# A change to a kernel

A Trainium2 kernel in raw Bass. Each change is traced through the code before it is run; then its result is given, and at the end why.

## The inputs

From the reference program:

~~~python
kernel_name = 'mk_prb_d2_jaxref_r4_139f95'
~~~

The reference program's inputs, by name, type and shape:

~~~text
L0_attn_x: float32 [4, 1024, 256]
L0_attn_W_qkv: float32 [256, 768]
L0_attn_b_qkv: float32 [768]
L0_attn_W_out: float32 [256, 256]
L0_attn_b_out: float32 [256]
L0_ffn_Wq: float32 [256, 256]
L0_ffn_routers: float32 [255, 256]
L0_ffn_leaf_keys: float32 [256, 256]
L0_ffn_leaf_values: float32 [256, 256]
L0_ffn_Wout_w: float32 [256, 256]
L0_ffn_Wout_b: float32 [256]
L1_attn_W_kqv: float32 [256, 768]
L1_attn_b_kqv: float32 [768]
L1_attn_W_o: float32 [256, 256]
L1_attn_b_o: float32 [256]
L1_ffn_router_w: float32 [256, 8]
L1_ffn_gate_w: float32 [8, 256, 256]
L1_ffn_up_w: float32 [8, 256, 256]
L1_ffn_down_w: float32 [8, 256, 256]
L1_ffn_shared_gate_w: float32 [256, 512]
L1_ffn_shared_up_w: float32 [256, 512]
L1_ffn_shared_down_w: float32 [512, 256]
~~~

## The kernel

This version passes the check below. Parts that the changes do not touch are left out, as marked.

~~~python
from contextlib import ExitStack
import concourse.bass as bass
from concourse import mybir
F32 = mybir.dt.float32
BF16 = mybir.dt.bfloat16
F32R = mybir.dt.float32r
ACT = mybir.ActivationFunctionType
ALU = mybir.AluOpType
AX = mybir.AxisListType
P = 128
B, T, D = 4, 1024, 256
N = B * T
NT = N // P
TB = T // P
KD = D // P
H, DK = 16, 16
NODE = 255
DEPTH = 8
E, ES = 8, 2
EA = E + ES
FF = 256
C = 512
NC_ = T // C
EPS = 1e-5
SCALE = 1.0 / DK ** 0.5
NEG = -1.0e30
LOWEST = -3.0e38
HP = 8
G4 = 4
NG = H // G4
PAIRS = [(0, 0), (0, 1), (1, 0), (1, 1), (0, 2), (2, 0)]
ROWS = len(PAIRS) * DK
ROWS_M = ROWS + 3
class Steps:
    def __init__(self, eng, sem):
        self.eng, self.sem, self.at, self.n, self.outer = eng, sem, 0, 0, []
    def did(self, instruction):
        instruction.then_inc(self.sem, 1)
        self.n += 1
        self.eng.wait_ge(self.sem, self.at + self.n)
    def enter(self, i, per):
        self.outer.append((self.at, self.n))
        self.at, self.n = self.at + self.n + i * per, 0
    def leave(self, count, per):
        assert self.n == per, (self.n, per)
        self.at, self.n = self.outer.pop()
        self.n += count * per
def spread(main, other):
    merged, k = [], 0
    for i, item in enumerate(main):
        merged.append(item)
        upto = len(other) * (i + 1) // len(main)
        merged += other[k:upto]
        k = upto
    return merged
steps = [(qc, kt) for qc in range(NC_) for kt in range(4 * (qc + 1))]
units = [(hh, i, part) for half in range(2) for hh in range(G4) for i in range(4 * half, 4 * half + 4)
         for part in range(1 + half)]
NS_, NU = len(steps), len(units)
AT = NU // 8
ALONE = NU // 2
AHEAD = NU // 4
KQ_ORDER = [0, 2, 1, 3]
NV = NC_ * EA
NQ = 2 * NV
def outputs(first, end):
    return [(e, 0, j - lag) for j in range(first, end + 1) for e, lag in (("O1", 0), ("O3", 1), ("O2", 0), ("O4", 1))
            if first <= j - lag < end]
def attention_order():
    def both_halves(kind, g):
        return [(kind, g, 0), (kind, g, 1)]
    first = NU // 3
    order = [("A", 0, u) for u in range(first)] + [("N", 0, 0), ("NT", 0, 0)]
    order += [("A", 0, u) for u in range(first, ALONE)] + [("R", 0, 0)]
    early = outputs(0, TB // 2)
    pending = None
    for g in range(NG):
        todo = [("A", g + 1, u) for u in range(NU)] if 0 < g < NG - 1 else []
        if g == 0:
            todo = [("A", 0, u) for u in range(ALONE, NU)]
        order += [("S0", g, 0), ("S1", g, 0)]
        transpose = []
        for t in range(NS_):
            found, todo = todo[:AT], todo[AT:]
            if found and not todo and found[0][1] > g:
                found += both_halves("N", g + 1)
            turn = g == 0 and t == 3
            more = t + 1 < NS_ and not turn
            order += found[0:2] + [("S0", g, t + 1)] * more + found[2:3] + [("S1", g, t + 1)] * more
            order += found[3:4] + [("PV", g, t)] + found[4:]
            if pending:
                order.append(pending)
                pending = None
            order += transpose
            transpose = both_halves("NT", g + 1) if ("N", g + 1, 1) in found else []
            if g + 1 == NG and t >= 5:
                order += early[:3]
                del early[:3]
            if t + 1 == NS_ or steps[t + 1][0] != steps[t][0]:
                order.append(("CE", g, steps[t][0]))
                pending = ("CT", g, steps[t][0])
            if turn:
                todo = [("A", 1, u) for u in range(NU)]
                order += [("N", 0, 1), *todo[:2], ("NT", 0, 1), *todo[2:6], ("RT", 0, 0), *todo[6:AHEAD],
                          ("S0", 0, 4), ("S1", 0, 4)]
                todo = todo[AHEAD:]
            if g == 0 and t == 0:
                order.append(("STATS", 0, 0))
        order += transpose
    return order + early + [pending] + outputs(TB // 2, TB)
def tile_order():
    order = [(e, 0) for e in ("T0", "T1", "T1L", "T2", "T3")]
    for j in range(TB):
        back, more = j > 0, j + 1 < TB
        for e in ("H0", "H1", "K0", "H2", "T0", "K0L", "H3", "K1", "H4", "K1A", "T1", "H5", "T1L", "H6",
                  "T2", "H7", "H8", "T3", "H9", "H10"):
            if e[0] == "H":
                order.append((e, j))
            elif e[0] == "K" and back:
                order.append((e, j - 1))
            elif e[0] == "T" and more:
                order.append((e, j + 1))
    return order + [(e, TB - 1) for e in ("K0", "K0L", "K1", "K1A")]
def expert_order():
    order = []
    for q in range(NQ + 2):
        for e, lag in (("G", 0), ("X", 1), ("U", 0), ("D", 2), ("M", 0)):
            if 0 <= q - lag < NQ:
                order.append((e, q - lag))
    return order
ATTENTION, TILES, EXPERTS = attention_order(), tile_order(), expert_order()
BOTH = spread(EXPERTS, TILES)
USES = [e for e in TILES if e[0] in ("T1", "T2", "T3", "K0", "K1")]
TILE_USE = {e: n for n, e in enumerate(USES)}
LAST_READ = {"T1": "xlow_ready", "T2": "half_ready", "T3": "tanh_done", "K0": "clow_ready", "K1": "x2_done"}
OWN = [(HP, HP + (H - HP + 1) // 2), (HP + (H - HP + 1) // 2, H)]
SHARE = [(0, 3), (3, 6), (6, HP)]
def a_bank(g, u):
    if g == 0 and u < ALONE:
        return (0, 1, 3, 4, 5, 6)[u % 6], 5
    return u % 2, 1
def output_banks(u):
    if u <= TB // 2:
        return 0, 1, u
    return (0, 3)[u % 2], (1, 4)[u % 2], u - 1
def q_span(qc, kt):
    first = max(qc * C, kt * P)
    return first, (qc + 1) * C - first
def build(nc, x, w_qkv, b_qkv, w_out, b_out0, wq, routersT, leafT, woutT, wout_b, w_kqv, b_kqv, b_kq, w_o,
          b_o, router_w, w_gate, w_up, w_down, out):
    ctx = ExitStack()
    with ctx:
        def sb(name, shape, dt=F32):
            return ctx.enter_context(nc.sbuf_tensor(name, shape, dt))
        xs = sb("xs", [P, NT, D])
        wqkv_r = sb("wqkv_r", [P, 2, KD, 3 * D], F32R)
        rq_r = sb("rq_r", [P, 2, KD, D], F32R)
        wout_r = sb("wout_r", [P, 2, KD, D], F32R)
        lw_r = sb("lw_r", [P, 2, KD, D], F32R)
        wkqv_r = sb("wkqv_r", [P, 2, KD, 3 * D], F32R)
        wo_r = sb("wo_r", [P, 2, KD, D], F32R)
        rw_r = sb("rw_r", [P, 2, KD, E], F32R)
        rw_s = sb("rw_s", [P, KD, E])
        bias_r = sb("bias_r", [2, 6 * D], F32R)
        BQKV, BOUT, BV, BO = 0, 3 * D, 4 * D, 5 * D
        ones_r = sb("ones_r", [2, P], F32R)
        bkq = sb("bkq", [P, 4])
        ident = sb("ident", [P, P])
        identb = sb("identb", [P, P], BF16)
        mask_n = sb("mask_n", [P, P], BF16)
        mask_t = sb("mask_t", [P, P], BF16)
        one = sb("one", [P, 1])
        pause = sb("pause", [P, 1])
        idle = sb("idle", [P, 3])
        half = sb("half", [P, TB])
        st = sb("st", [P, 2 * TB, 6])
        mv = sb("mv", [P, 2 * TB, 2])
        var = sb("var", [P, 2 * TB])
        rstd = sb("rstd", [P, 2 * TB])
        xbT = sb("xbT", [P, 2, KD, T], F32R)
        nmp = sb("nmp", [P, G4, TB, 2])
        nm = sb("nm", [P, TB, G4])
        nmr = sb("nmr", [P, TB, G4])
        nmb = sb("nmb", [P, TB, G4], BF16)
        ns = sb("ns", [P, TB, 3, G4])
        rc = sb("rc", [P, G4, G4])
        LG = sb("LG", [P, TB, E])
        LP = sb("LP", [P, TB, E])
        CMB = sb("CMB", [P, TB, E])
# ... lines 190 to 194 left out
        AREA = 26944
# ... lines 196 to 198 left out
        def take(shape, dt=F32, rows=P):
            words = 1
            for n in shape:
                words *= n
            if dt == BF16:
                words //= 2
            pieces.append(nc.alloc_sbuf_tensor_at(f"piece{len(pieces)}", [rows, *shape], dt, offset=base + 4 * free[0]))
            free[0] += (words + 7) // 8 * 8
            assert free[0] <= AREA, free[0]
            return pieces[-1][(slice(None),) * (1 + len(shape))]
        parts = take([4, 3, T], BF16)
        QS = [take([G4, T], BF16) for _ in range(2)]
        KS = [take([G4, T], BF16) for _ in range(2)]
        rest_at, free[0] = free[0], 0
        QS.append(take([G4, T], BF16))
        KS.append(take([G4, T], BF16))
        assert free[0] <= 4 * 3 * T // 2
        free[0] = 4 * 3 * T // 2 + G4 * T // 2
        cT = [take([2, KD, P], F32R) for _ in range(2)]
        free[0] = rest_at
        pt_at = free[0]
        PT = [take([G4, C]) for _ in range(2)]
        vaug = take([TB, H, 32])
        ctxN = take([TB, D])
        CA = take([C])
        NR = take([T], BF16, rows=3 * G4)
        cT8 = take([T], rows=E)
        free[0] = pt_at
        XF = [take([C]) for _ in range(2)]
        RR = take([C])
# ... lines 229 to 232 left out
        SG = [take([C]) for _ in range(2)]
        HS = [take([C]) for _ in range(2)]
        HF = [take([C]) for _ in range(2)]
        h_at = free[0]
        HR = [take([2, C], F32R) for _ in range(4)]
        tiles_at = free[0]
        free[0] = h_at
        YT = take([KD, NC_, C])
        free[0] = tiles_at
        prod = take([H, H, DK])
        qkv = [take([H, 3, DK]) for _ in range(2)]
        gates = [take([D]) for _ in range(2)]
        xn = [take([D]) for _ in range(2)]
        xnT = [take([2, KD, P], F32R) for _ in range(2)]
        att = take([H, H])
        prob = take([H, H])
        mx = take([H])
        sums = take([H])
        ctx0 = [take([H, DK]) for _ in range(2)]
        tree = [take([2 ** l]) for l in range(1, DEPTH)]
        leaf = [take([D // 2, 2]) for _ in range(2)]
        clT = [take([2, 4, P], F32R) for _ in range(2)]
        free[0] = 0
        wq_s, rT_s, lT_s, wwT_s = (take([KD, D]) for _ in range(4))
        wqkv_s, wkqv_s = (take([KD, 3 * D]) for _ in range(2))
        wout_s, wo_s = (take([KD, D]) for _ in range(2))
        eraw = [take([KD, 3 * FF]) for _ in range(2)]
        ehl = [take([2, KD, 3 * FF], F32R) for _ in range(2)]
        assert free[0] <= tiles_at
        free[0] = tiles_at
        braw = take([7 * D], rows=1)
        blow = take([6 * D], F32R, rows=1)
        plain_ones = take([C], rows=ES)
        PS = ctx.enter_context(nc.psum_tensor("PS", [P, 8, C], F32))
        ACC, TILE = 3, 7
        scr_parts = nc.dram_tensor("scr_parts", (4, P, 3, T), BF16).ap()
        scr_ones = nc.dram_tensor("scr_ones", (3 * G4, T), BF16).ap()
        scr_cmb = nc.dram_tensor("scr_cmb", (EA, T), F32).ap()
        scr_w = nc.dram_tensor("scr_w", (EA, P, 2, KD, 3 * FF), F32).ap()
        s = {name: ctx.enter_context(nc.semaphore(name)) for name in (
            "folds_loaded x_loaded others_loaded wqkv_loaded w_loaded const_done fold_done high_done low_done rest_done brow_loaded "
            "bsum_ready blow_ready bias_ready ones_stored consts_ready eraw0 eraw1 ehigh_done elow0 elow1 e_stored0 e_stored1 "
            "d_step p_step "
            "var_ready rstd_ready xn_ready xT_done xhigh_ready xlow_ready half_ready proj1_done "
            "proj2_done qkv_ready tanh_done gate_ready mulp_done part_reduced shifted probs_ready "
            "leaf_ready ctx_ready backT_done chigh_ready clow_ready out_done x2_done "
            "aug_ready ln_ready lnT_done bhigh_ready blow2_ready kq_done kq_evac parts_ready "
            "parts_stored v_done v_evac lshifted lprobs_ready cmb_ready cmbT_done cmbT_ready "
            "cmb_stored stack0 stack1 stack2 neg0 neg1 neg2 a_scored a_maxed ns_ready nsT_done nr_ready "
            "s_scored p_ready pv_done c_evac ctxT_done cn_done woT_done wohigh_ready wolow_ready "
            "wo_done wo_added "
            "ew0 ew1 ec0 ec1 gu_done silu_done hs_ready hf_ready hhigh_ready hlow_ready y_done "
            "y_evac yT_done y_added stored").split()}
        stack, neg = [s["stack0"], s["stack1"], s["stack2"]], [s["neg0"], s["neg1"], s["neg2"]]
        eraw_loaded = [s["eraw0"], s["eraw1"]]
        elow_done = [s["elow0"], s["elow1"]]
        e_stored = [s["e_stored0"], s["e_stored1"]]
        ew, ec = [s["ew0"], s["ew1"]], [s["ec0"], s["ec1"]]
        def W(eng, name, b, per, c):
            if c > 0:
                eng.wait_ge(s[name] if isinstance(name, str) else name, b * per + c)
        block = ctx.enter_context(nc.Block())
        @block.sync
        def _(sp):
            xv = x.rearrange("(n p) d -> p n d", p=P)
            wv = lambda w: w.rearrange("(k p) n -> p k n", p=P)
            row = lambda a: a.rearrange("(o n) -> o n", o=1)
            sp.dma_start(xs[:, 0:TB, :], xv[:, 0:TB, :]).then_inc(s["x_loaded"], 16)
            for dst, src in ((wq_s, wq), (rT_s, routersT), (lT_s, leafT), (wwT_s, woutT)):
                sp.dma_start(dst, wv(src)).then_inc(s["folds_loaded"], 16)
            sp.wait_ge(s["consts_ready"], 1)
            sp.dma_start(scr_ones, NR).then_inc(s["ones_stored"], 16)
            for c in range(NC_):
                sp.dma_start(scr_cmb[E:EA, c * C:(c + 1) * C], plain_ones).then_inc(s["ones_stored"], 16)
            for o, src in ((0, b_qkv), (3 * D, b_out0), (6 * D, wout_b), (5 * D, b_o)):
                sp.dma_start(braw[:, o:o + src.shape[0]], row(src)).then_inc(s["brow_loaded"], 16)
            sp.dma_start(braw[:, 4 * D:5 * D], row(b_kqv)[:, 2 * D:3 * D]).then_inc(s["brow_loaded"], 16)
            sp.dma_start(wqkv_s, wv(w_qkv)).then_inc(s["wqkv_loaded"], 16)
            for dst, src in ((wout_s, w_out), (wkqv_s, w_kqv), (wo_s, w_o), (rw_s[:, :, :], router_w)):
                sp.dma_start(dst, wv(src)).then_inc(s["w_loaded"], 16)
            sp.dma_start(bkq[:, :], b_kq).then_inc(s["w_loaded"], 16)
            for e in range(EA + 1):
                if e < EA:
                    if e >= 2:
                        sp.wait_ge(elow_done[e % 2], e // 2)
                    for o, w in enumerate((w_gate, w_up, w_down)):
                        sp.dma_start(eraw[e % 2][:, :, o * FF:(o + 1) * FF], wv(w[e])).then_inc(eraw_loaded[e % 2], 16)
                if e == 1:
                    for i in range(1, B):
                        sp.dma_start(xs[:, i * TB:(i + 1) * TB, :], xv[:, i * TB:(i + 1) * TB, :]).then_inc(s["others_loaded"], 16)
                if e >= 1:
                    sp.wait_ge(elow_done[(e - 1) % 2], (e - 1) // 2 + 1)
                    sp.dma_start(scr_w[e - 1], ehl[(e - 1) % 2].bitcast(F32)).then_inc(e_stored[(e - 1) % 2], 16)
            def attention(b):
                def store_parts(n):
                    W(sp, "parts_ready", b, 8, 4 * n + 4)
                    for blk in KQ_ORDER[2 * n:2 * n + 2]:
                        sp.dma_start(scr_parts[blk], parts[:, blk, :, :]).then_inc(s["parts_stored"], 16)
                def load_stack(g):
                    if g % 2 == 0:
                        W(sp, "parts_stored", b, 64, 32 * (g // 2) + 32)
                    W(sp, "pv_done", b, NG * NS_, NS_ * (g - 2))
                    p0 = (g % 2) * G4 * DK
                    for dst, base, side in ((KS, 0, 1), (QS, 2, 0)):
                        for r, pair in enumerate(PAIRS):
                            src = scr_parts[base + g // 2, p0:p0 + G4 * DK, pair[side], :]
                            sp.dma_start(dst[g % 3][r * DK:(r + 1) * DK, :, :],
                                         src.rearrange("(h d) t -> d h t", d=DK)).then_inc(stack[g % 3], 16)
                    if g < 3:
                        sp.dma_start(KS[g][ROWS:ROWS_M, :, :], scr_ones.rearrange("(p h) t -> p h t", h=G4)).then_inc(stack[g], 16)
                def load_neg(g):
                    for c in range(2):
                        W(sp, "nr_ready", b, 2 * NG, 2 * g + c + 1)
                        t = slice(c * C, (c + 1) * C)
                        for p in range(3):
                            sp.dma_start(QS[g % 3][ROWS + p:ROWS + p + 1, :, t], NR[p * G4:(p + 1) * G4, t]).then_inc(neg[g % 3], 16)
                store_parts(0)
                load_stack(0)
                load_stack(1)
                store_parts(1)
                load_neg(0)
                W(sp, "cmbT_ready", b, 2, 2)
                sp.dma_start(scr_cmb[0:E, :], cT8).then_inc(s["cmb_stored"], 16)
                load_stack(2)
                load_neg(1)
                load_stack(3)
                load_neg(2)
                load_neg(3)
            def load_cb(e, slot):
                src = scr_cmb[bass.ds(e, 1), :].partition_broadcast(P).rearrange("p o t -> p (o t)")
                sp.dma_start(cb[slot], src).then_inc(ec[slot], 16)
            def experts(b):
                W(sp, "pv_done", b, NG * NS_, NG * NS_)
                W(sp, "cmb_stored", b, 16, 16)
                for e in range(2):
                    load_cb(e, e)
                for e in range(2, EA):
                    W(sp, "hf_ready", b, NQ, 4 * (e - 1))
                    load_cb(e, e % 2)
                W(sp, "y_added", b, TB, TB)
                ov = out.rearrange("(b n p) d -> b p n d", p=P, b=B)
                sp.dma_start(ov[bass.ds(b, 1), :, :, :].rearrange("o p n d -> p (o n) d"),
                             xs[:, bass.ds(b * TB, TB), :]).then_inc(s["stored"], 16)
            for slot in range(2):
                sp.wait_ge(e_stored[slot], 16 * (EA // 2))
            with sp.Fori(0, B - 1) as b:
                attention(b)
                experts(b)
            attention(B - 1)
            experts(B - 1)
            sp.wait_ge(s["stored"], B * 16)
        @block.gpsimd
        def _(pool):
            G = nc.gpsimd
            step = Steps(pool, s["p_step"])
            step.did(G.memset(ident[:, :], 0.0))
            step.did(G.affine_select(out=ident[:, :], in_=ident[:, :], compare_op=ALU.not_equal, fill=1.0,
                                     base=0, pattern=[[-1, P]], channel_multiplier=1))
            G.memset(NR, 1.0)
            step.did(G.memset(plain_ones, 1.0))
            G.tensor_scalar(ones_r[:, :], plain_ones[:, 0:P], 1.0, None, ALU.mult).then_inc(s["consts_ready"], 1)
# ... lines 394 to 402 left out
            def power(n, sl):
                pool.wait_ge(s["var_ready"], n)
                lo = sl * TB
                G.tensor_tensor(rstd[:, lo:lo + TB], var[:, lo:lo + TB], half[:, :], ALU.pow).then_inc(s["rstd_ready"], 1)
            def tile(kind, j, bt):
# ... lines 408 to 421 left out
                for l in levels:
# ... lines 423 to 428 left out
                    if l == DEPTH - 1:
                        W(pool, "backT_done", bt, TB, j - 1)
                    to = leaf[sl] if l == DEPTH - 1 else tree[l].rearrange("p (n c) -> p n c", c=2)
                    step.did(G.tensor_tensor(to[:, :, 1], tree[l - 1], g[:, m - 1:2 * m - 1], ALU.mult))
                    i = G.tensor_tensor(to[:, :, 0], tree[l - 1], to[:, :, 1], ALU.subtract)
                    if l < DEPTH - 1:
                        step.did(i)
                    else:
                        i.then_inc(s["leaf_ready"], 1)
                if 6 <= h < 6 + len(SHARE):
# ... lines 439 to 446 left out
            def expert(kind, q, b):
# ... lines 448 to 450 left out
                e, c = divmod(v, 2)
                if q % 4 == 2 and 2 <= e + 1 < EA:
                    W(pool, "y_done", b, NQ, 4 * e)
                    rest(2)
                    load_weights(e + 1)
                if v % 2 == 0 and q % 2 == 0:
                    W(pool, ec[e % 2], b, 16 * 5, 16 * (e // 2 + 1))
                W(pool, "hs_ready", b, NQ, q + 1)
                W(pool, "hlow_ready", b, NQ, q - 1)
                G.tensor_tensor(HF[q % 2], HS[q % 2], cb[e % 2][:, c * C:(c + 1) * C], ALU.mult).then_inc(s["hf_ready"], 1)
            def rest(i):
                G.tensor_tensor(idle[:, i:i + 1], one[:, :], one[:, :], ALU.mult)
            def load_weights(e):
                G.dma_start(ww[e % 2], scr_w[e]).then_inc(ew[e % 2], 16)
            def both(b, events):
                for kind, n in events:
                    if kind[0] in "THK":
                        tile(kind, n, b + 1)
                    else:
                        expert(kind, n, b)
            def start(b):
                W(pool, "ln_ready", b, TB, 1)
                rest(0)
                G.memset(vaug[:, :, :, DK:32], 1.0).then_inc(s["aug_ready"], 1)
                W(pool, "pv_done", b, NG * NS_, 3 * NS_)
                rest(1)
                for e in range(2):
                    load_weights(e)
# ... lines 479 to 481 left out
            for kind, j in TILES:
                tile(kind, j, 0)
                if kind == "H9" and j < EA // 2:
                    pool.wait_ge(s["ehigh_done"], 2 * j + 2)
                    G.tensor_tensor(ehl[1][:, 1, :, :], eraw[1], ehl[1][:, 0, :, :].bitcast(F32), ALU.subtract).then_inc(elow_done[1], 1)
# ... lines 487 to 500 left out
        def _(dve):
            V = nc.vector
            step = Steps(dve, s["d_step"])
            def low(to, whole, high):
                return V.tensor_tensor(to, whole, high.bitcast(F32), ALU.subtract)
            def norm_stats(tile0, sl, first=0):
                lo = sl * TB
                V.memset(pause[:, :], 0.0)
                for j in range(first, TB):
                    i = V.bn_stats(st[:, lo + j, :], xs[:, tile0 + j, :])
                step.did(i)
                V.memset(pause[:, :], 0.0)
                for j in range(TB):
                    i = V.bn_aggr(mv[:, lo + j, :], st[:, lo + j, :])
                step.did(i)
                V.tensor_scalar(var[:, lo:lo + TB], mv[:, lo:lo + TB, 1], EPS, None, ALU.add).then_inc(s["var_ready"], 1)
# ... lines 517 to 532 left out
                def scores(a, z):
                    return V.tensor_tensor(prod[:, a:z, :, :], q[:, a:z, :].unsqueeze(2).to_broadcast([P, z - a, H, DK]),
                                           k.unsqueeze(1).to_broadcast([P, z - a, H, DK]), ALU.mult)
                def values(a, z):
                    return V.tensor_tensor(prod[:, a:z, :, :], prob[:, a:z, :].unsqueeze(2).to_broadcast([P, z - a, DK, H]),
                                           v.rearrange("p g d -> p d g").unsqueeze(1).to_broadcast([P, z - a, DK, H]), ALU.mult)
                def summed(a, z):
                    return V.tensor_reduce(att[:, a:z, :], prod[:, a:z, :, :], AX.X, ALU.add)
# ... lines 541 to 588 left out
            def expert(kind, q, b):
                if kind == "M":
                    W(dve, "silu_done", b, NQ, q + 1)
                    W(dve, "gu_done", b, 2 * NQ, 2 * q + 2)
                    W(dve, "hf_ready", b, NQ, q - 1)
                    V.tensor_tensor(HS[q % 2], SG[q % 2], PS[:, (2 * q + 1) % 3, :], ALU.mult).then_inc(s["hs_ready"], 1)
                elif kind == "X":
                    W(dve, "hhigh_ready", b, NQ, q + 1)
                    low(HR[q % 4][:, 1, :], HF[q % 2], HR[q % 4][:, 0, :]).then_inc(s["hlow_ready"], 1)
            def both(b, events):
                for kind, n in events:
                    if kind[0] in "THK":
                        tile(kind, n, b + 1)
                    else:
                        expert(kind, n, b)
                for j in range(TB):
                    W(dve, "yT_done", b, TB, j + 1)
                    V.tensor_tensor(xs[:, b * TB + j, :], PS[:, j % 2, 0:D], xs[:, b * TB + j, :], ALU.add).then_inc(s["y_added"], 1)
            def attention(b, more):
                dve.wait_ge(s["x2_done"], b * TB + TB)
                norm_stats(b * TB, 1, TB - 1)
# ... lines 610 to 626 left out
                for kind, g, u in ATTENTION:
                    if kind == "A":
                        hh, i, part = units[u]
                        w = min(C, (i + 1) * P - part * C)
                        W(dve, "a_scored", b, NG * NU, g * NU + u + 1)
                        V.tensor_reduce(nmp[:, hh, i, part:part + 1], PS[:, a_bank(g, u)[0], 0:w], AX.X, ALU.max).then_inc(s["a_maxed"], 1)
                    elif kind == "N":
                        W(dve, "a_maxed", b, NG * NU, NU // 3 if (g, u) == (0, 0) else (g + 1) * NU)
                        W(dve, "nsT_done", b, 2 * NG, 2 * g - 1 + u)
                        i = slice(4 * u, 4 * u + 4)
                        step.did(V.tensor_reduce(nm[:, i, :].rearrange("p i h -> p h i"), nmp[:, :, i, :], AX.X, ALU.max))
# ... lines 638 to 642 left out
                        V.tensor_copy(ns[:, i, 1, :], nmb[:, i, :])
                        V.tensor_tensor(ns[:, i, 2, :], nmr[:, i, :], nmb[:, i, :], ALU.subtract).then_inc(s["ns_ready"], 1)
                    elif kind == "STATS":
                        if more:
                            norm_stats((b + 1) * TB, 0)
                    elif kind == "R":
# ... lines 649 to 666 left out
                    elif kind == "CT":
                        k = 2 * g + u
                        W(dve, "ctxT_done", b, 2 * NG, k + 1)
                        got = PS[:, 2, :].rearrange("p (q h e) -> p q h e", q=4, h=G4)
                        step.did(V.reciprocal(rc[:, :, :], got[:, :, :, DK]))
                        V.tensor_tensor(ctxN[:, 4 * u:4 * u + 4, g * G4 * DK:(g + 1) * G4 * DK].rearrange("p q (h d) -> p q h d", d=DK),
                                        got[:, :, :, 0:DK], rc[:, :, :].unsqueeze(3).to_broadcast([P, 4, G4, DK]),
                                        ALU.mult).then_inc(s["cn_done"], 1)
                    elif kind == "O2":
# ... lines 676 to 681 left out
            def low_xb(b, j):
                W(dve, "bhigh_ready", b, TB, j + 1)
                t = slice(j * P, (j + 1) * P)
                low(xbT[:, 1, :, t], PS[:, 4 + j % 2, 0:D].rearrange("p (k t) -> p k t", k=KD), xbT[:, 0, :, t]).then_inc(s["blow2_ready"], 1)
            dve.wait_ge(s["rstd_ready"], 1)
            marks = [i for i, e in enumerate(TILES) if e[0] in ("H1", "H8")][:EA]
            for i, (kind, j) in enumerate(TILES):
                tile(kind, j, 0)
                if (kind, j) == ("H4", 0):
# ... lines 691 to 693 left out
                    i_low.then_inc(s["rest_done"], 1)
                if i in marks and marks.index(i) % 2 == 0:
                    e = marks.index(i)
                    dve.wait_ge(s["ehigh_done"], e + 1)
# ... lines 698 to 711 left out
        def _(act):
            A = nc.scalar
# ... lines 714 to 741 left out
            def expert(kind, q, b):
                if kind == "G":
                    W(act, "gu_done", b, 2 * NQ, 2 * q + 1)
                    W(act, "hs_ready", b, NQ, q - 1)
                    A.activation(SG[q % 2], PS[:, (2 * q) % 3, :], ACT.Silu).then_inc(s["silu_done"], 1)
                elif kind == "X":
                    W(act, "hf_ready", b, NQ, q + 1)
                    W(act, "y_done", b, NQ, q - 3)
                    A.copy(HR[q % 4][:, 0, :], HF[q % 2]).then_inc(s["hhigh_ready"], 1)
            def both(b, events):
                for kind, n in events:
                    if kind[0] in "THK":
                        tile(kind, n, b + 1)
                    else:
                        expert(kind, n, b)
                W(act, "y_done", b, NQ, NQ)
                A.copy(YT[:, 0, :, :], PS[:, ACC:ACC + 2, :])
                A.copy(YT[:, 1, :, :], PS[:, ACC + 2:ACC + 4, :]).then_inc(s["y_evac"], 1)
            def attention(b):
                for j in range(TB):
                    W(act, "lnT_done", b, TB, j + 1)
                    A.copy(xbT[:, 0, :, j * P:(j + 1) * P], PS[:, 4 + j % 2, 0:D].rearrange("p (k t) -> p k t", k=KD)).then_inc(s["bhigh_ready"], 1)
                for u in range(8):
                    W(act, "kq_done", b, 8, u + 1)
                    W(act, "parts_ready", b, 8, u - 1)
                    blk = KQ_ORDER[u // 2]
                    c = u % 2
                    A.activation(XF[u % 2], PS[:, u % 4, :], ACT.Identity, bias=bkq[:, blk:blk + 1])
                    A.activation(parts[:, blk, 0, c * C:(c + 1) * C], PS[:, u % 4, :], ACT.Identity,
                                 bias=bkq[:, blk:blk + 1]).then_inc(s["kq_evac"], 1)
                for j in range(TB):
                    W(act, "v_done", b, TB, j + 1)
                    if j == 0:
                        W(act, "aug_ready", b, 1, 1)
                    A.copy(vaug[:, j, :, 0:DK], PS[:, 4 + j % 2, 0:D].rearrange("p (h d) -> p h d", d=DK))
                    A.copy(LG[:, j, :], PS[:, 4 + j % 2, D:D + E]).then_inc(s["v_evac"], 1)
                for kind, g, u in ATTENTION:
                    if kind == "NT":
                        W(act, "nsT_done", b, 2 * NG, 2 * g + u + 1)
                        if u == 0 and g > 0:
                            W(act, neg[g - 1], b, 96 * (1 + (g == 1)), 96)
                        A.copy(NR[:, u * C:(u + 1) * C], PS[0:3 * G4, 2, :]).then_inc(s["nr_ready"], 1)
                    elif kind == "R":
                        W(act, "lshifted", b, 1, 1)
                        A.activation(LP[:, :, :], LP[:, :, :], ACT.Exp).then_inc(s["lprobs_ready"], 1)
                    elif kind == "RT":
                        for c in range(2):
                            W(act, "cmbT_done", b, 2, c + 1)
                            A.copy(cT8[:, c * C:(c + 1) * C], PS[0:E, 2, :]).then_inc(s["cmbT_ready"], 1)
                    elif kind in ("S0", "S1"):
                        w, p = q_span(*steps[u])[1], int(kind[1])
                        if p == 0:
                            W(act, "pv_done", b, NG * NS_, g * NS_ + u - 1)
                        W(act, "s_scored", b, 2 * NG * NS_, 2 * (g * NS_ + u) + p + 1)
                        A.activation(PT[u % 2][:, 2 * p:2 * p + 2, 0:w], PS[:, 3 + 2 * p:5 + 2 * p, 0:w], ACT.Exp,
                                     scale=SCALE).then_inc(s["p_ready"], 1)
                    elif kind == "CE":
                        k = 2 * g + u
                        W(act, "pv_done", b, NG * NS_, g * NS_ + (4 if u == 0 else NS_))
                        W(act, "ctxT_done", b, 2 * NG, k)
                        A.copy(CA, PS[:, 7, :]).then_inc(s["c_evac"], 1)
                    elif kind == "O1":
                        W(act, "woT_done", b, TB, u + 1)
                        W(act, "wo_done", b, TB, u - 1)
                        A.copy(cT[u % 2][:, 0, :, :], PS[:, output_banks(u)[0], 0:D].rearrange("p (k t) -> p k t", k=KD)).then_inc(s["wohigh_ready"], 1)
            act.wait_ge(s["bsum_ready"], 1)
            A.copy(bias_r[0:1, :], braw[:, 0:6 * D]).then_inc(s["high_done"], 1)
            act.wait_ge(s["wqkv_loaded"], 16)
            A.copy(wqkv_r[:, 0, :, :], wqkv_s).then_inc(s["high_done"], 1)
            act.wait_ge(s["fold_done"], 1)
            A.copy(rq_r[:, 0, :, :], PS[:, 0:2, 0:D])
            A.copy(lw_r[:, 0, :, :], PS[:, 2:4, 0:D]).then_inc(s["high_done"], 1)
            marks = [i for i, e in enumerate(TILES) if e[0] in ("H0", "H7")][:EA]
            for i, (kind, j) in enumerate(TILES):
                tile(kind, j, 0)
                if (kind, j) == ("T3", 0):
                    act.wait_ge(s["w_loaded"], 5 * 16)
                    for r, w in ((wout_r, wout_s), (wkqv_r, wkqv_s), (wo_r, wo_s), (rw_r, rw_s[:, :, :])):
                        A.copy(r[:, 0, :, :], w).then_inc(s["high_done"], 1)
                if i in marks:
# ... lines 822 to 834 left out
        def _(pe):
            M = nc.tensor
            def three(to, left, right, start, stop=True, blocks=range(KD)):
                passes = [(k, a, z) for k in blocks for a, z in ((0, 0), (0, 1), (1, 0))]
                for n, (k, a, z) in enumerate(passes):
                    last = M.matmul(to, left(a, k), right(z, k), start=start and n == 0, stop=stop and n + 1 == len(passes))
                return last
            def bias(to, at, n):
                M.matmul(to, ones_r[:, :], bias_r[:, at:at + n], start=True, stop=False)
# ... lines 844 to 854 left out
            def tile(kind, j, bt):
# ... lines 856 to 866 left out
                elif kind in ("T2", "T3"):
                    left = lambda a, k: xnT[sl][:, a, k, :]
                    if kind == "T2":
                        W(pe, "xlow_ready", bt, TB, j + 1)
                        bias(PS[:, TILE, :], BQKV, C)
                        three(PS[:, TILE, :], left, lambda z, k: wqkv_r[:, z, k, 0:C], False).then_inc(s["proj1_done"], 1)
                    else:
                        bias(PS[:, TILE, 0:D], BQKV + C, D)
                        three(PS[:, TILE, 0:D], left, lambda z, k: wqkv_r[:, z, k, C:3 * D], False)
# ... lines 876 to 890 left out
            def expert(kind, q, b):
                v, f = divmod(q, 2)
                e, c = divmod(v, 2)
                if kind in ("G", "U"):
                    n = 2 * q + (kind == "U")
                    if kind == "G" and q == 4 * e:
                        W(pe, ew[e % 2], b, 16 * 5, 16 * (e // 2 + 1))
                    if n >= 3:
                        W(pe, "hs_ready" if (n - 3) % 2 else "silu_done", b, NQ, (n - 3) // 2 + 1)
                    o = (n % 2) * FF + f * P
                    three(PS[:, n % 3, :], lambda a, k: ww[e % 2][:, a, k, o:o + P], lambda z, k: xbT[:, z, k, c * C:(c + 1) * C],
                          True).then_inc(s["gu_done"], 1)
                elif kind == "D":
                    W(pe, "hlow_ready", b, NQ, q + 1)
                    for m in range(KD):
                        last = three(PS[:, ACC + 2 * m + c, :], lambda a, k: ww[e % 2][:, a, k, 2 * FF + m * P:2 * FF + (m + 1) * P],
                                     lambda z, k: HR[q % 4][:, z, :], e == 0 and f == 0, stop=e == EA - 1 and f == 1, blocks=[f])
                    last.then_inc(s["y_done"], 1)
            def both(b, events):
                for kind, n in events:
                    if kind[0] in "THK":
                        tile(kind, n, b + 1)
                    else:
                        expert(kind, n, b)
                W(pe, "y_evac", b, 1, 1)
                for j in range(TB):
                    W(pe, "y_added", b, TB, j - 1)
                    for m in range(KD):
                        last = M.transpose(PS[:, j % 2, m * P:(m + 1) * P], YT[:, m, j // 4, (j % 4) * P:(j % 4 + 1) * P], ident[:, :])
                    last.then_inc(s["yT_done"], 1)
            def attention(b):
# ... lines 922 to 942 left out
                for kind, g, u in ATTENTION:
                    Q, K = QS[g % 3], KS[g % 3]
                    if kind == "A":
                        hh, i, part = units[u]
                        w = min(C, (i + 1) * P - part * C)
                        if u == 0:
                            n = 16 * 2 * len(PAIRS)
                            W(pe, stack[g % 3], b, n + 16 + n * (g % 3 == 0), n + 16 + n * (g == 3))
                        if g == 0 and u == 0:
                            W(pe, "v_evac", b, TB, TB)
                        bank, later = a_bank(g, u)
                        W(pe, "a_maxed", b, NG * NU, g * NU + u - later)
                        diag = (i + 1) * P - part * C <= C
                        last = M.matmul(PS[:, bank, 0:w], Q[0:ROWS, hh, i * P:(i + 1) * P], K[0:ROWS, hh, part * C:part * C + w],
                                        start=True, stop=not diag)
                        if diag:
                            last = M.matmul(PS[:, bank, w - P:w], identb[:, :], mask_n[:, :], start=False, stop=True)
                        last.then_inc(s["a_scored"], 1)
                    elif kind == "NT":
                        W(pe, "ns_ready", b, 2 * NG, 2 * g + u + 1)
                        W(pe, "cn_done", b, 2 * NG, 2 * (g - 1) + 1)
                        if u == 1:
                            W(pe, "nr_ready", b, 2 * NG, 2 * g + 1)
                        for j in range(4):
                            last = M.transpose(PS[0:3 * G4, 2, j * P:(j + 1) * P], ns[:, 4 * u + j, :, :].rearrange("p a h -> p (a h)"), ident[:, :])
                        last.then_inc(s["nsT_done"], 1)
                    elif kind == "RT":
                        W(pe, "cmb_ready", b, 1, 1)
                        W(pe, "nr_ready", b, 2 * NG, 2)
                        for c in range(2):
                            W(pe, "cmbT_ready", b, 2, c)
                            for j in range(4):
                                last = M.transpose(PS[0:E, 2, j * P:(j + 1) * P], CMB[:, 4 * c + j, :], ident[:, :])
                            last.then_inc(s["cmbT_done"], 1)
                    elif kind in ("S0", "S1"):
                        qc, kt = steps[u]
                        q0, w = q_span(qc, kt)
                        p = int(kind[1])
                        if u == 0 and p == 0:
                            W(pe, neg[g % 3], b, 96 * (1 + (g % 3 == 0)), 48 if g == 0 else 96 * (g // 3 + 1))
                            if g == 0:
                                W(pe, "a_maxed", b, NG * NU, ALONE)
                        elif g == 0 and u == 4 and p == 0:
                            W(pe, neg[0], b, 2 * 96, 96)
                        W(pe, "p_ready", b, 2 * NG * NS_, 2 * (g * NS_ + u) + p - 1)
                        for hh in (2 * p, 2 * p + 1):
                            diag = q0 == kt * P
                            last = M.matmul(PS[:, 3 + hh, 0:w], K[0:ROWS_M, hh, kt * P:(kt + 1) * P], Q[0:ROWS_M, hh, q0:q0 + w],
                                            start=True, stop=not diag)
                            if diag:
                                last = M.matmul(PS[:, 3 + hh, 0:P], identb[:, :], mask_t[:, :], start=False, stop=True)
                        last.then_inc(s["s_scored"], 1)
                    elif kind == "PV":
                        qc, kt = steps[u]
                        q0, w = q_span(qc, kt)
                        W(pe, "p_ready", b, 2 * NG * NS_, 2 * (g * NS_ + u) + 2)
                        if kt == 0:
                            W(pe, "c_evac", b, 2 * NG, 2 * g + qc)
                            if g == 0:
                                W(pe, "v_evac", b, TB, TB)
                        for hh in range(G4):
                            last = M.matmul(PS[32 * hh:32 * hh + 32, 7, q0 - qc * C:q0 - qc * C + w], vaug[:, kt, g * G4 + hh, :],
                                            PT[u % 2][:, hh, 0:w], start=kt == 0, stop=kt == 4 * qc + 3)
                        last.then_inc(s["pv_done"], 1)
                    elif kind == "CT":
                        k = 2 * g + u
                        W(pe, "c_evac", b, 2 * NG, k + 1)
                        W(pe, "cn_done", b, 2 * NG, k)
                        W(pe, "nr_ready", b, 2 * NG, 2 * min(NG, g + 1 + u))
                        W(pe, "cmbT_ready", b, 2, 2)
                        for j in range(4):
                            last = M.transpose(PS[:, 2, j * P:(j + 1) * P], CA[:, j * P:(j + 1) * P], ident[:, :])
                        last.then_inc(s["ctxT_done"], 1)
                    elif kind == "O1":
                        W(pe, "cn_done", b, 2 * NG, 2 * (NG - 1) + 1 + u // 4)
                        W(pe, "wolow_ready", b, TB, output_banks(u)[2])
                        for k in range(KD):
                            last = M.transpose(PS[:, output_banks(u)[0], k * P:(k + 1) * P], ctxN[:, u, k * P:(k + 1) * P], ident[:, :])
                        last.then_inc(s["woT_done"], 1)
                    elif kind == "O3":
                        W(pe, "wolow_ready", b, TB, u + 1)
                        W(pe, "wo_added", b, TB, output_banks(u)[2])
                        to = PS[:, output_banks(u)[1], 0:D]
# ... lines 1026 to 1037 left out
def kernel(**inputs):
# ... lines 1039 to 1058 left out
    aps = [nc.dram_tensor(f"in_{k}", v.shape, mybir.dt.from_np(v.dtype), kind="ExternalInput").ap() for k, v in laid.items()]
    out = nc.dram_tensor("out_0", (N, D), F32, kind="ExternalOutput").ap()
# ... lines 1061 to 1064 left out
~~~

## The check

Each version is built for the chip and then run in the instruction-level simulator with its race detector on. The run must end, and the outputs must be finite and agree with the reference within bounds. A version can fail by a data race, a semaphore race, a deadlock, NaN or inf, wrong values, a read of memory that it has not written, or a refusal by the build. The simulator fills memory that was never written with NaN and refuses most reads of bytes that still belong to an earlier tile.

## Change 1, to the kernel above

~~~diff
--- before.py
+++ after.py
@@ -58,8 +58,6 @@
          for part in range(1 + half)]
 NS_, NU = len(steps), len(units)
 AT = NU // 8
-ALONE = NU // 2
-AHEAD = NU // 4
 KQ_ORDER = [0, 2, 1, 3]
 NV = NC_ * EA
 NQ = 2 * NV
@@ -71,21 +69,18 @@
         return [(kind, g, 0), (kind, g, 1)]
     first = NU // 3
     order = [("A", 0, u) for u in range(first)] + [("N", 0, 0), ("NT", 0, 0)]
-    order += [("A", 0, u) for u in range(first, ALONE)] + [("R", 0, 0)]
+    order += [("A", 0, u) for u in range(first, NU)] + [("N", 0, 1), ("NT", 0, 1), ("R", 0, 0)]
     early = outputs(0, TB // 2)
     pending = None
     for g in range(NG):
-        todo = [("A", g + 1, u) for u in range(NU)] if 0 < g < NG - 1 else []
-        if g == 0:
-            todo = [("A", 0, u) for u in range(ALONE, NU)]
+        todo = [("A", g + 1, u) for u in range(NU)] if g + 1 < NG else []
         order += [("S0", g, 0), ("S1", g, 0)]
         transpose = []
         for t in range(NS_):
             found, todo = todo[:AT], todo[AT:]
-            if found and not todo and found[0][1] > g:
+            if found and not todo:
                 found += both_halves("N", g + 1)
-            turn = g == 0 and t == 3
-            more = t + 1 < NS_ and not turn
+            more = t + 1 < NS_
             order += found[0:2] + [("S0", g, t + 1)] * more + found[2:3] + [("S1", g, t + 1)] * more
             order += found[3:4] + [("PV", g, t)] + found[4:]
             if pending:
@@ -99,11 +94,8 @@
             if t + 1 == NS_ or steps[t + 1][0] != steps[t][0]:
                 order.append(("CE", g, steps[t][0]))
                 pending = ("CT", g, steps[t][0])
-            if turn:
-                todo = [("A", 1, u) for u in range(NU)]
-                order += [("N", 0, 1), *todo[:2], ("NT", 0, 1), *todo[2:6], ("RT", 0, 0), *todo[6:AHEAD],
-                          ("S0", 0, 4), ("S1", 0, 4)]
-                todo = todo[AHEAD:]
+            if g == 0 and t == 2:
+                order.append(("RT", 0, 0))
             if g == 0 and t == 0:
                 order.append(("STATS", 0, 0))
         order += transpose
@@ -136,7 +128,7 @@
 OWN = [(HP, HP + (H - HP + 1) // 2), (HP + (H - HP + 1) // 2, H)]
 SHARE = [(0, 3), (3, 6), (6, HP)]
 def a_bank(g, u):
-    if g == 0 and u < ALONE:
+    if g == 0:
         return (0, 1, 3, 4, 5, 6)[u % 6], 5
     return u % 2, 1
 def output_banks(u):
@@ -981,7 +973,7 @@
                         if u == 0 and p == 0:
                             W(pe, neg[g % 3], b, 96 * (1 + (g % 3 == 0)), 48 if g == 0 else 96 * (g // 3 + 1))
                             if g == 0:
-                                W(pe, "a_maxed", b, NG * NU, ALONE)
+                                W(pe, "a_maxed", b, NG * NU, NU)
                         elif g == 0 and u == 4 and p == 0:
                             W(pe, neg[0], b, 2 * 96, 96)
                         W(pe, "p_ready", b, 2 * NG * NS_, 2 * (g * NS_ + u) + p - 1)
~~~

### Trace

1. The diff, hunk by hunk.
 - Hunk 1 drops the constants `ALONE` and `AHEAD`.
 - Hunk 2 rewrites the opening of `attention_order`. All group 0 scoring units ("A"), then `("N",0,1)`, `("NT",0,1)` and `("R",0,0)`, now stand before the first S step. `todo` becomes group g+1's units for every g below 3.
 - Hunk 3 removes the `turn` block and puts `("RT",0,0)` after t=2.
 - Hunk 4 gives all of group 0 the six banks 0, 1, 3, 4, 5, 6 in `a_bank`, with lag 5.
 - Hunk 5 raises the PE wait before the first S from `ALONE` to `NU` on `a_maxed`. The `neg` wait two lines above it is untouched.

2. Numbers. `units` holds 16 entries for half 0 and 32 for half 1, so NU=48, AT=6, first=16 and the old ALONE=24. `steps` holds 4+8, so NS_=12. The new order opens with A0 0..15, N00, NT00, A0 16..47, N01, NT01, R, S0 0, S1 0. Group 0's loop then issues A1 in sixes over t=0..7. N(1,0) and N(1,1) end `found` at t=7, and both NT(1,·) follow PV 8. No printed line still uses a removed name.

3. Do the six banks overlap a live unit? Unit u waits for `a_maxed` of u-5 and reuses the bank of unit u-6, whose reduction is the (u-5)th. Unit 6 waits for 1; unit 30 waits for 25, and its bank was unit 24's; unit 47 waits for 42, and its bank was unit 41's. At the hand-over, group 1 unit 0 takes bank 0 and waits for 48+0-1=47, while bank 0's last user was unit 42 (reduction 43). Unit 1 takes bank 1, waits for 48, and unit 43 was its last user. Closed by the line `W(pe, "a_maxed", b, NG * NU, g * NU + u - later)`.

4. Do the first S matmuls hit a bank that DVE is still reducing? S0 writes banks 3 and 4, and S1 writes 5 and 6. PE now waits for `a_maxed` 48 at S0 u=0, so every group 0 unit has been read. S1 follows on the same queue. Units of group 1 use only banks 0 and 1. PV uses 7, and NT, RT and CT use 2.

5. Does bank 2 stay ordered? NT(0,1) waits for `nr_ready` 1, which follows ACT's copy of NT(0,0). RT waits for `nr_ready` 2 and `cmb_ready` 1, and its second half waits for `cmbT_ready` 1. CT(0,0), after t=4, waits for `nr_ready` 2*min(4,1)=2 and `cmbT_ready` 2. NT(1,0) waits for `cn_done` 1, which CT(0,0) supplies. Each user waits for the previous evacuation.

6. Is there a cycle? N(0,1) needs `a_maxed` 48, all earlier on DVE. PE's NT(0,1) needs `ns_ready` 2, and ACT's needs `nsT_done` 2. SP's `load_neg(0)` needs `nr_ready` 1 and 2, both now available before any S. SP then waits for `cmbT_ready` 2, which RT gives after t=2. Until then PE needs only stack[0], stack[1] and neg[0], all issued earlier on SP. ACT's NT(1,0) needs neg[0] at 96, already issued. CT(0,1) falls in group 1 at t=0 and needs `nr_ready` 4, which NT(1,0) and NT(1,1) gave at t=8 of group 0. R's body is partly left out; the printed ACT half waits for `lshifted`, which is in the same relative place on DVE and ACT. No cycle appears in printed lines.

7. What does the untouched `neg` wait mean under the new order? SP runs `for c in range(2): W(sp, "nr_ready", b, 2 * NG, 2 * g + c + 1)` and after each wait issues three DMAs that do `.then_inc(neg[g % 3], 16)`. So c=0 contributes 48 to neg[0] and c=1 contributes another 48. PE at S0 u=0 waits for `48 if g == 0`, and at u=4 for 96. The value 48 is meant to say that c=0's rows have landed.

8. What made 48 unambiguous before? The old order had NT(0,1) after the turn at t=3, behind S0 u=0 on PE. `nr_ready` 2 needs `nsT_done` 2, which needs PE's NT(0,1). Therefore c=1's DMAs could not be issued until PE had passed the wait for 48, and only c=0's increments could meet it.

9. The same place in the new order, by hand with b=0. PE executes NT(0,1) before S0 u=0. ACT copies the second half of NR and raises `nr_ready` to 2, which releases SP to issue c=1's three DMAs. Nothing in that chain requires c=0's DMAs to have completed: SP waits only for `nr_ready` between the two halves, and the first wait on neg[0] anywhere is PE's at S0. ACT's wait on neg[0] belongs to NT(1,0), much later. Six DMAs on one semaphore may thus be in flight while PE waits for 48 out of 96.

10. Could queue order rescue it? All six are issued from SP, but the Trainium skill's page "DMA: Bandwidth & Descriptors" says completion is not FIFO per issuing engine, and that two DMAs in flight sharing a semaphore let a wait pass on the later one's early increments. Count 48 can therefore come partly from c=1. The 32 units of A between NT00 and NT01 give c=0 a long head start in time, but that is not an order.

11. Consequence. S0 u=0 reads `Q[0:ROWS_M, hh, 0:512]` with rows 96..98 written by c=0. If c=1's increments fill the count, those rows may be stale or unwritten. The same missing order is a potential data race on QS[0], but it exists only through the ambiguous wait. The wait for 96 at u=4 is full and sound, yet comes four steps too late.

12. Other shared counts. stack[0]'s wait for 208 is its full total until `load_stack(3)`, which is gated by `pv_done` 12. neg[0] for group 3 waits for 192, also full. Removing the turn disturbs neither.

13. Weighing. Banks, progress and bank 2 reuse hold. The 48 wait on neg[0] can now be met by increments of unordered DMAs on every schedule's ordering graph, even if values come out right. The forecast is that the race detector reports this as a semaphore race, ahead of the dependent data race on QS[0].

Verdict before the run: it fails with a semaphore race (chance of passing: 8 in 100).

### Result

The version failed with a semaphore race.

~~~text
SemaphoreRace: SP (I-267) increments semaphore 168:neg0 from 48 to 64 and is not ordered after PE (I-8427)'s wait for it >= 48, which can be met by SP (I-261) (incremented it to 16), SP (I-262) (incremented it to 32), SP (I-263) (incremented it to 48) and also by SP (I-262) (incremented it to 32), SP (I-263) (incremented it to 48) and this update: on hardware the wait may pass after either.
~~~

## Trying a fix

Steps 7 to 10 found this: SP (I-261) to (I-263) are likely the c=0 DMAs, I-267 a c=1 DMA, and PE (I-8427) the 48 wait on neg0. PE must ask for all 96; a semaphore per half would need more lines.

~~~diff
--- before.py
+++ after.py
@@ -972,5 +972,5 @@
                         p = int(kind[1])
                         if u == 0 and p == 0:
-                            W(pe, neg[g % 3], b, 96 * (1 + (g % 3 == 0)), 48 if g == 0 else 96 * (g // 3 + 1))
+                            W(pe, neg[g % 3], b, 96 * (1 + (g % 3 == 0)), 96 * (g // 3 + 1))
                             if g == 0:
                                 W(pe, "a_maxed", b, NG * NU, NU)
~~~

At g=0 the wait becomes 96, which only all six DMAs supply. Group 3's increments need `nr_ready` 7, which ACT gives long after that wait. No cycle arises: PE's NT(0,1) precedes S0, so `nr_ready` 2 does not depend on the wait. The u=4 wait stays, redundant but sound. The remaining risk is a second fault in the left-out R or N bodies, hidden until now. Chance of passing: 90 in 100.

The patched version passed the check.

The run confirms that a full wait on neg0 passes the check; the patched version was not run on a chip. The patch cures the fault but adds more order than needed: S0 and S1 at u=0 to 3 read Q columns 0 to 511 and now also wait for c=1's rows. The wait at u=4 is left redundant.

## Why change 1 failed

The message rests on this rule: an increment that a wait did not count is safe when it is ordered after the wait, or after the increments that the wait counted. SP had neither order between the halves. Before the change, `NT(0,1)` behind the first S0 on PE supplied the first. The Trainium skill's DMA page supports the rule: a shared count can pass early. A chip could therefore read stale rows of `QS[0]` (not run).

The trace in hindsight. Steps 7 to 9 decided it: part of the count on neg0, with nothing keeping c=1's DMAs behind PE's wait. Step 10 gave the completion rule.

Step 6 leaned on left-out lines for R, and said so. The patched version keeps the change's order and banks and passes, which settles the doubts about deadlock and the six banks for the check. Step 11's dependent data race hung on the same wait and is gone now that the wait asks for 96.

To carry over. When a reorder moves the producer of a later DMA batch ahead of a wait for a partial count on the semaphore both batches share, check what still orders the later batch's increments after that wait or after the increments that it counts.
